# A change to a kernel

A Trainium2 kernel in Tile for eight cores. Each change is traced through the code before it is run; then its result is given, and at the end why.

## The inputs

From the reference program:

~~~python
kernel_name = 'mk_hybrid_d1_jaxref_r8_f5436a'
~~~

The reference program's inputs, by name, type and shape, before any split over the cores:

~~~text
L0_attn_a_x: bfloat16 [1, 2048, 256]
L0_attn_a_w_q: bfloat16 [256, 256]
L0_attn_a_w_k: bfloat16 [256, 256]
L0_attn_a_w_v: bfloat16 [256, 256]
L0_attn_a_w_o: bfloat16 [256, 256]
L0_attn_b_weight_qkv: bfloat16 [768, 256]
L0_attn_b_weight_out: bfloat16 [256, 256]
L0_ffn_SU_ug: bfloat16 [256]
L0_ffn_SU_dp: bfloat16 [1024]
L0_ffn_Wscale_ug: bfloat16 [2048]
L0_ffn_Wscale_dp: bfloat16 [256]
L0_ffn_W_up: bfloat16 [1024, 256]
L0_ffn_W_gate: bfloat16 [1024, 256]
L0_ffn_W_down: bfloat16 [256, 1024]
~~~

## The kernel

This version passes the check below.

~~~python
import numpy as np
import ml_dtypes
from contextlib import ExitStack
import concourse.bass as bass
import concourse.tile as tile
from concourse import mybir
bf = mybir.dt.bfloat16
f32 = mybir.dt.float32
ACT = mybir.ActivationFunctionType
OP = mybir.AluOpType
ET = mybir.EngineType
ALL = ("core_a", "core_b", "hbm")
GROUPS = [list(range(8))]
EPS = 1e-5
SMAX = 78.0
KW = 544
def input_shard_spec():
    return {
        "L0_ffn_W_up": (ALL, None),
        "L0_ffn_W_gate": (ALL, None),
        "L0_ffn_W_down": (ALL, None),
        "L0_ffn_Wscale_dp": (ALL,),
        "L0_attn_b_weight_out": (ALL, None),
    }
def _hadamard(n):
    h = np.array([[1.0]])
    while h.shape[0] < n:
        h = np.block([[h, h], [h, -h]])
    return h
def kernel(tc, ins, outs):
    nc = tc.nc
    out = outs[0]
    x = ins["L0_attn_a_x"]
    b16 = ml_dtypes.bfloat16
    ctab_np = np.zeros((128, 384 + 64 + 128), np.float32)
    ctab_np[:, 448:576] = np.kron(np.eye(8), np.ones((16, 16)))
    ctab_np[:, 0:128] = np.eye(128)
    ctab_np[:, 128:256] = _hadamard(128)
    ctab_np[:, 256:384] = -_hadamard(128)
    for r in range(2):
        for i in range(16):
            ctab_np[64 * r + i, 384 + np.arange(4) * 16 + i] = 1.0
    ctab = nc.inline_tensor(ctab_np.astype(b16), name="ctab")
    h8_np = np.einsum("ab,po->pbao", _hadamard(8), np.eye(32) / 32).reshape(32, 2048)
    h8tab = nc.inline_tensor(h8_np.astype(b16), name="h8tab")
    m4_np = np.stack([((np.arange(128) // 16) % 4 == m) * 1.0 for m in range(4)], 1).astype(np.float32)
    eyetab = nc.inline_tensor(np.eye(128, dtype=np.float32), name="eyetab")
    m4tab = nc.inline_tensor(m4_np, name="m4tab")
    kktab = nc.inline_tensor(np.arange(1024, dtype=np.float32)[None, :], name="kktab")
    qtok_np = (8 * np.arange(128)[None, :, None] + np.arange(8)[:, None, None]).astype(np.float32)
    qtab = nc.inline_tensor(qtok_np, name="qtab")
    mt_np = np.zeros((8, 128, 128), np.float32)
    for c in range(8):
        for r in range(2):
            for i in range(16):
                mt_np[c, 64 * r + i, :] = np.where(8 * i + c - np.arange(128) >= 0, 0.0, -30000.0)
    mtab = nc.inline_tensor(mt_np.astype(b16), name="mtab")
    pid = nc.sync.partition_id()
    with ExitStack() as st:
        cp = st.enter_context(tc.sbuf_pool(name="cp", bufs=1))
        wp = st.enter_context(tc.sbuf_pool(name="wp", bufs=3))
        pps = st.enter_context(tc.psum_pool(name="pps", bufs=2))
        ppa = st.enter_context(tc.psum_pool(name="ppa", bufs=1))
        ppm = st.enter_context(tc.psum_pool(name="ppm", bufs=1))
        turn = [0, None]
        def mm_tile(shape, dtype=f32):
            turn[0] ^= 1
            return ppm.tile(shape, dtype, name="mm", tag="mm%d" % (turn[0] if turn[1] is None else turn[1]))
        ct = cp.tile([128, 576], bf, name="ct")
        m4 = cp.tile([128, 4], f32, name="m4")
        mT = cp.tile([128, 128], bf, name="mT")
        xo = cp.tile([128, 2, 256], bf, name="xo")
        xa_ = cp.tile([128, 256], bf, name="xa_")
        xr = cp.tile([128, 256], bf, name="xr")
        xs = [cp.tile([128, 256], bf, name="x%d" % g) for g in range(2)]
        wq = cp.tile([128, 2, 256], bf, name="wq")
        wk = cp.tile([128, 2, 256], bf, name="wk")
        wv = cp.tile([128, 2, 256], bf, name="wv")
        wo = cp.tile([128, 2, 256], bf, name="wo")
        def wview(name):
            return ins[name].rearrange("(c p) f -> p c f", p=128)
        def chunk_view(lo):
            return x[0, lo:lo + 1024, :].rearrange("(e p) d -> e p d", p=128)[bass.ds(pid, 1), :, :].rearrange("e p d -> p (e d)")
        nc.scalar.dma_start(out=xs[0][:], in_=x[0, 0:128, :])
        xov = x[0].rearrange("(h i e) d -> i h e d", h=2, e=8)
        nc.sync.dma_start(out=xo[:], in_=xov[:, :, bass.ds(pid, 1), :].rearrange("i h e d -> i h (e d)"))
        nc.scalar.dma_start(out=ct[:], in_=ctab[:, :])
        nc.sync.dma_start(out=xa_[:], in_=chunk_view(0))
        nc.scalar.dma_start(out=wk[:], in_=wview("L0_attn_a_w_k"))
        nc.sync.dma_start(out=wq[:], in_=wview("L0_attn_a_w_q"))
        nc.scalar.dma_start(out=wv[:], in_=wview("L0_attn_a_w_v"))
        nc.sync.dma_start(out=mT[:], in_=mtab[bass.ds(pid, 1), :, :].rearrange("e p f -> p (e f)"))
        nc.sync.dma_start(out=xs[1][:], in_=x[0, 128:256, :])
        nc.sync.dma_start(out=xr[:], in_=chunk_view(1024))
        wu = cp.tile([128, 2, 256], bf, name="wu")
        wd = cp.tile([32, 1024], bf, name="wd")
        wob = cp.tile([32, 256], bf, name="wob")
        h8 = cp.tile([32, 2048], bf, name="h8")
        wvb = cp.tile([128, 2, 256], bf, name="wvb")
        wsc = cp.tile([128, 2], bf, name="wsc")
        wsd = cp.tile([32, 1], bf, name="wsd")
        su = cp.tile([128, 2], bf, name="su")
        sdp = cp.tile([128, 8], bf, name="sdp")
        nc.gpsimd.dma_start(out=m4[:], in_=m4tab[:, :])
        eye32 = cp.tile([128, 128], f32, name="eye32")
        nc.sync.dma_start(out=wu[:, 0, :], in_=ins["L0_ffn_W_up"][:, :])
        nc.sync.dma_start(out=wu[:, 1, :], in_=ins["L0_ffn_W_gate"][:, :])
        nc.sync.dma_start(out=wd[:], in_=ins["L0_ffn_W_down"][:, :])
        nc.sync.dma_start(out=h8[:], in_=h8tab[:, :])
        nc.sync.dma_start(out=wob[:], in_=ins["L0_attn_b_weight_out"][:, :])
        nc.sync.dma_start(out=wvb[:], in_=ins["L0_attn_b_weight_qkv"].rearrange("(t c p) e -> t p c e", t=3, p=128)[2])
        with nc.allow_non_contiguous_dma(reason="small scale vectors"):
            nc.sync.dma_start(out=wsc[:], in_=ins["L0_ffn_Wscale_ug"].rearrange("(g c p) -> p g c", g=2, c=8)[:, :, bass.ds(pid, 1)].rearrange("p g c -> p (g c)"))
            nc.sync.dma_start(out=wsd[:], in_=ins["L0_ffn_Wscale_dp"].rearrange("(p f) -> p f", f=1))
            nc.sync.dma_start(out=su[:], in_=ins["L0_ffn_SU_ug"].rearrange("(c p) -> p c", p=128))
            nc.sync.dma_start(out=sdp[:], in_=ins["L0_ffn_SU_dp"].rearrange("(c p) -> p c", p=128))
        nc.sync.dma_start(out=wo[:], in_=wview("L0_attn_a_w_o"))
        nc.sync.dma_start(out=eye32[:], in_=eyetab[:, :])
        ident = ct[:, 0:128]
        Hm = ct[:, 128:256]
        Hn = ct[:, 256:384]
        same_head = ct[:, 448:576]
        irep = ct[:, 384:448].rearrange("p (m q) -> p m q", m=4)
        nhalf = cp.tile([128, 4], f32, name="nhalf")
        warm = cp.tile([128, 512], bf, name="warm")
        every = cp.tile([128, 8, 832], bf, name="every")
        kvl = [cp.tile([128, KW], bf, name="kv%d" % j) for j in range(2)]
        kvs = [cp.tile([128, KW], bf, name="kvs%d" % j) for j in range(2)]
        kvr = [cp.tile([128, 8 * KW], bf, name="kvr%d" % j) for j in range(2)]
        qm = [[cp.tile([128, 4, 128], bf, name="qm%d%d" % (h, g)) for g in range(2)] for h in range(2)]
        OW = [264, 256]
        og = [cp.tile([128, 8, OW[b]], bf, name="og%d" % b) for b in range(2)]
        bmax = cp.tile([128, 4], f32, name="bmax")
        rr = cp.tile([128, 2], f32, name="rr")
        sr = cp.tile([128, 2, 128], bf, name="sr")
        qs, qy, ql = ([cp.tile([128, 2, 128], bf, name="%s%d" % (n, h)) for h in range(2)] for n in ("qs", "qy", "ql"))
        def kv_of(j):
            return (kvl[j], 0) if j < 2 else (kvr[j // 8], (j % 8) * KW)
        def kt(j, r, hg):
            t, o = kv_of(j)
            return t[64 * r:64 * r + 64, o + hg * 128:o + (hg + 1) * 128]
        def vaug(j, h):
            t, o = kv_of(j)
            return t[:, o + 256 + 17 * h:o + 288 + 17 * h]
        cols = [0]
        def mm(o, **kw):
            cols[0] += int(np.prod(o.shape[1:]))
            nc.tensor.matmul(o, **kw)
        def tr(o, i, idn):
            cols[0] += 128
            nc.tensor.transpose(o, i, idn)
        def ln_stats(src, mv):
            s6 = wp.tile([128, 6], f32, name="s6")
            nc.vector.bn_stats(s6[:], src)
            nc.vector.bn_aggr(mv, s6[:])
        def ln_rstd(mv, rs, n):
            ve = wp.tile([128, 4], f32, name="ve")
            nc.gpsimd.tensor_scalar(ve[:, 0:n], mv[:, 0:n, 1], EPS, 1.0, op0=OP.add, op1=OP.mult)
            nc.gpsimd.tensor_tensor(rs[:, 0:n], ve[:, 0:n], nhalf[:, 0:n], op=OP.pow)
        def norm_dve(dst, src, mv, rs, i):
            nc.vector.tensor_scalar(dst, src, mv[:, i, 0:1], rs[:, i:i + 1], op0=OP.subtract, op1=OP.mult)
        def transposes(src):
            pt = mm_tile([128, 2, 128], bf)
            for c in range(2):
                tr(pt[:, c, :], src[:, c * 128:(c + 1) * 128], ident)
            return pt
        def kv_mm(xnT, pk, pv):
            for hg in range(2):
                for c in range(2):
                    mm(pk[:, hg * 128:(hg + 1) * 128], lhsT=wk[:, c, hg * 128:(hg + 1) * 128], rhs=xnT[:, c, :], start=(c == 0), stop=(c == 1))
            for c in range(2):
                mm(pv, lhsT=xnT[:, c, :], rhs=wv[:, c, :], start=(c == 0), stop=(c == 1))
        acc = [ppa.tile([128, 4, 128], f32, name="acc%d" % b, tag="acc%d" % b) for b in range(2)]
        first = [[True] * 4, [True] * 4]
        def make_sets(b, j):
            n = 128 - max(0, 16 * (j - 8 * b))
            return [(b, j, (0,)), (b, j, (1,))] if n > 64 else [(b, j, (0, 1))]
        def emit_scores(s):
            b, j, hgs = s
            jd = j - 8 * b
            q0 = max(0, 16 * jd)
            n = 128 - q0
            ps = pps.tile([128, 2, 512], f32, name="ps", tag="ps")
            for hi, hg in enumerate(hgs):
                ov = [ps[:, r, hi * 4 * n:(hi + 1) * 4 * n].rearrange("p (m q) -> p m q", m=4) for r in range(2)]
                for r in range(2):
                    nc.tensor.matmul(ov[r], lhsT=kt(j, r, hg), rhs=qm[b][hg][64 * r:64 * r + 64, :, q0:128], start=True, stop=(jd < 0))
                if jd >= 0:
                    for r in range(2):
                        nc.tensor.matmul(ov[r][:, :, 0:16], lhsT=mT[64 * r:64 * r + 64, :], rhs=irep[64 * r:64 * r + 64, :, :], start=False, stop=True)
            w = len(hgs) * 4 * n
            pt = wp.tile([128, 2, 512], bf, name="pt", tag="pt", bufs=4)
            nc.scalar.activation(pt[:, :, 0:w], ps[:, :, 0:w], ACT.Exp)
            return pt
        def emit_pv(s, pt, last):
            b, j, hgs = s
            q0 = max(0, 16 * (j - 8 * b))
            n = 128 - q0
            for hi, hg in enumerate(hgs):
                for r in range(2):
                    for m in range(4):
                        h = hg * 8 + r * 4 + m
                        o = (hi * 4 + m) * n
                        nc.tensor.matmul(acc[b][32 * m:32 * m + 32, hg * 2 + r, q0:128], lhsT=vaug(j, h), rhs=pt[:, r, o:o + n],
                                         start=first[b][m], stop=last, skip_group_check=True, tile_position=(0, 32 * m))
                        first[b][m] = False
        def fill(s, n):
            b, j, hgs = s
            hg = hgs[-1]
            while n > 0:
                w = 2 if n > 128 else 1
                n -= 256
                nc.tensor.matmul(acc[b][0:32, hg * 2:hg * 2 + w, :], lhsT=warm[:, 0:32], rhs=warm[:, 0:w * 128], start=False, stop=False,
                                 skip_group_check=True, tile_position=(0, 0))
        done = set()
        xnk = {}
        def ones(dst):
            nc.gpsimd.memset(dst[:, 256:528].rearrange("p (h a) -> p h a", a=17)[:, :, 16:17], 1.0)
            nc.gpsimd.memset(dst[:, 528:KW], 1.0)
        def src_of(j):
            return {"a": xa_, "r": xr, 0: xs[0], 1: xs[1]}[j][:]
        def act_mean(src, nm):
            junk = wp.tile([128, 256], bf, name="junk")
            nc.scalar.activation(junk[:], src, ACT.Copy, scale=-1.0 / 256, accum_out=nm)
        def act_var(src, nm, ss):
            junk = wp.tile([128, 256], bf, name="junk")
            nc.scalar.activation(junk[:], src, ACT.Square, bias=nm, accum_out=ss)
        def rstd_ss(ss, rs):
            ve = wp.tile([128, 1], f32, name="ves")
            nc.gpsimd.tensor_scalar(ve[:], ss, 1.0 / 256, EPS, op0=OP.mult, op1=OP.add)
            nc.gpsimd.tensor_tensor(rs, ve[:], nhalf[:, 0:1], op=OP.pow)
        def norm_nm(eng, dst, src, nm, rs):
            eng.tensor_scalar(dst, src, nm, rs, op0=OP.add, op1=OP.mult)
        def chunk_T(j):
            pt = transposes(xnk[j])
            xnT = wp.tile([128, 2, 128], bf, name="xnTk")
            nc.vector.tensor_copy(xnT[:], pt[:])
            xnk[j] = xnT
        def v_evac(eng, dst, pk):
            eng(dst[:, 256:528].rearrange("p (h a) -> p h a", a=17)[:, :, 0:16], pk[:, 256:512].rearrange("p (h a) -> p h a", a=16))
        def chunk_KV(j, act=False):
            dst = {"a": kvs[0], "r": kvs[1], 1: kvl[1]}[j]
            if act:
                pk = pps.tile([128, 512], f32, name="ps", tag="ps")
            else:
                pk = mm_tile([128, 512])
            kv_mm(xnk[j], pk[:, 0:256], pk[:, 256:512])
            ev = (lambda o, i: nc.scalar.activation(o, i, ACT.Copy)) if act else nc.vector.tensor_copy
            ev(dst[:, 0:256], pk[:, 0:256])
            v_evac(ev, dst, pk)
            done.add(j)
        def bcast(dst, src):
            with tc.collective(replica_groups=GROUPS, shared_outs=[dst], sems=1) as cc:
                (recv,) = cc.sems
                inc = cc.remote_dma_broadcast_einops(dst, src, remote_sem=recv, repeat="R p f -> S p R f")
                cc.wait_inc(recv, inc, acquire=[dst])
        def share_kv(i):
            bcast(kvr[i][:].rearrange("p (r f) -> p r f", r=8), kvs[i][:])
            done.update(range(max(2, 8 * i), 8 * i + 8))
        def q_ln(h):
            mv = wp.tile([128, 1, 2], f32, name="mvq")
            rs = wp.tile([128, 1], f32, name="rsq")
            ln_stats(xo[:, h, :], mv[:, 0, :])
            ln_rstd(mv, rs, 1)
            return mv, rs
        def q_bound(h, g, yb):
            mm(yb[:, g, :], lhsT=sr[:, g, :], rhs=qy[h][:, g, :], start=True, stop=True, skip_group_check=True)
        def q_limit(h, g, yb):
            nc.vector.scalar_tensor_tensor(ql[h][:, g, :], yb[:, g, :], SMAX * SMAX / 256, qs[h][:, g, :], op0=OP.is_le, op1=OP.mult)
        def q_variants(h, g, ms):
            for m in ms:
                nc.vector.tensor_scalar(qm[h][g][:, m, :], ql[h][:, g, :], m4[:, m:m + 1], None, op0=OP.mult)
        def q_flag():
            for h in range(2):
                yb = mm_tile([128, 2, 128])
                for g in range(2):
                    q_bound(h, g, yb)
                nc.vector.tensor_reduce(bmax[:, 2 * h:2 * h + 2], yb[:], axis=mybir.AxisListType.X, op=OP.max)
        def q_mm(xnT, outs_):
            for hg in range(2):
                for c in range(2):
                    mm(outs_[hg], lhsT=wq[:, c, hg * 128:(hg + 1) * 128], rhs=xnT[:, c, :], start=(c == 0), stop=(c == 1))
        def gen_weights():
            wsh = cp.tile([128, 832], bf, name="wsh")
            dg = wp.tile([128, 2, 128], bf, name="dg")
            wscf = wp.tile([128, 2], f32, name="wscf")
            suf = wp.tile([128, 2], f32, name="suf")
            wsdf = wp.tile([32, 1], f32, name="wsdf")
            dgd = wp.tile([32, 2048], bf, name="dgd")
            nc.vector.tensor_copy(wscf[:], wsc[:])
            nc.vector.tensor_scalar(suf[:], su[:], 1.0 / 16, None, op0=OP.mult)
            nc.vector.tensor_copy(wsdf[:], wsd[:])
            for g in range(2):
                nc.vector.tensor_scalar(dg[:, g, :], ident, wscf[:, g:g + 1], None, op0=OP.mult)
            yield
            nc.vector.tensor_scalar(dgd[:], h8[:], wsdf[:, 0:1], None, op0=OP.mult)
            pt = mm_tile([128, 2, 2, 128])
            for g in range(2):
                for hf in range(2):
                    mm(pt[:, g, hf, :], lhsT=wu[:, g, hf * 128:(hf + 1) * 128], rhs=dg[:, g, :], start=True, stop=True)
            T = wp.tile([128, 2, 2, 128], bf, name="Tug")
            nc.vector.tensor_copy(T[:], pt[:])
            yield
            ph = mm_tile([128, 2, 2, 128])
            for hf in range(2):
                mm(ph[:, :, hf, :], lhsT=Hm, rhs=T[:, :, 0, :], start=True, stop=False)
                mm(ph[:, :, hf, :], lhsT=(Hm if hf == 0 else Hn), rhs=T[:, :, 1, :], start=False, stop=True)
            wug = wsh[:, 0:512].rearrange("p (g h i) -> p g h i", g=2, h=2)
            for hf in range(2):
                nc.vector.tensor_scalar(wug[:, :, hf, :], ph[:, :, hf, :], suf[:, hf:hf + 1], None, op0=OP.mult)
            yield
            pd = mm_tile([128, 8, 32])
            for bb in range(8):
                mm(pd[:], lhsT=wd[:, bb * 128:(bb + 1) * 128], rhs=dgd[:, bb * 256:(bb + 1) * 256], start=(bb == 0), stop=(bb == 7))
            cur = wp.tile([128, 8, 32], bf, name="bf0")
            nc.vector.tensor_copy(cur[:], pd[:])
            yield
            pw = mm_tile([128, 2, 32])
            for c in range(2):
                mm(pw[:, c, :], lhsT=wob[:, c * 128:(c + 1) * 128], rhs=ident[0:32, 0:32], start=True, stop=True)
            wobT = wp.tile([128, 2, 32], bf, name="wobT")
            nc.vector.tensor_copy(wobT[:], pw[:])
            yield
            pw2 = mm_tile([128, 2, 32])
            for eh in range(2):
                for c in range(2):
                    mm(pw2[:, eh, :], lhsT=wvb[:, c, eh * 128:(eh + 1) * 128], rhs=wobT[:, c, :], start=(c == 0), stop=(c == 1))
            nc.vector.tensor_copy(wsh[:, 768:832].rearrange("p (a o) -> p a o", a=2), pw2[:])
            yield
            pd2 = mm_tile([128, 8, 32])
            mm(pd2[:], lhsT=Hm, rhs=cur[:], start=True, stop=True)
            nc.vector.tensor_tensor(wsh[:, 512:768].rearrange("p (a o) -> p a o", a=8), pd2[:], sdp[:, :, None].broadcast_to([128, 8, 32]), op=OP.mult)
            yield
            bcast(every[:], wsh[:])
            done.add("w")
            yield
            q_flag()
        ftile = [None]
        def keep(t2, n):
            if t2:
                for _ in range(n):
                    mm(ftile[0][:], lhsT=warm[:, 0:128], rhs=warm[:], start=True, stop=True)
        def lnT(src, t2, n, scale=True):
            mv = wp.tile([128, 1, 2], f32, name="mvt")
            rs = wp.tile([128, 1], f32, name="rst")
            ln_stats(src, mv[:, 0, :])
            keep(t2, n)
            ln_rstd(mv, rs, 1)
            yield
            xn = wp.tile([128, 256], bf, name="xnt")
            if scale:
                norm_dve(xn[:], src, mv, rs, 0)
            else:
                nc.vector.tensor_scalar(xn[:], src, mv[:, 0, 0:1], None, op0=OP.subtract)
                xb = wp.tile([128, 256], f32, name="xb")
                nc.vector.tensor_copy(xb[:], src)
                rs = (rs, xb)
            yield
            pt = transposes(xn)
            xT = wp.tile([128, 2, 128], bf, name="xTt")
            nc.vector.tensor_copy(xT[:], pt[:])
            keep(t2, 1)
            yield
            return xT, rs
        def gu(pg, pu, u0, w, xT):
            for o, base in ((pg, 256), (pu, 0)):
                for i in range(w):
                    for c in range(2):
                        mm(o[:, i, :], lhsT=every[:, u0 + i, base + c * 128:base + (c + 1) * 128], rhs=xT[:, c, :], start=(c == 0), stop=(c == 1))
        def ffn(src, py, first, t2, n):
            xT, _ = yield from lnT(src, t2, n)
            a = wp.tile([128, 8, 128], bf, name="a_ffn")
            def down(i):
                mm(py, lhsT=a[:, i, :], rhs=every[:, :, 512 + i * 32:512 + (i + 1) * 32], start=(first and i == 0), stop=(i == 7), skip_group_check=True)
            if not t2:
                for u in range(2):
                    pg, pu = mm_tile([128, 4, 128]), mm_tile([128, 4, 128])
                    gu(pg, pu, u * 4, 4, xT)
                    th = wp.tile([128, 4, 128], f32, name="th")
                    sg = wp.tile([128, 4, 128], f32, name="sg")
                    nc.scalar.activation(th[:], pg[:], ACT.Tanh, scale=0.5)
                    yield
                    nc.vector.scalar_tensor_tensor(sg[:], th[:], 1.0, pg[:], op0=OP.add, op1=OP.mult)
                    nc.vector.scalar_tensor_tensor(a[:, u * 4:u * 4 + 4, :], sg[:], 0.5, pu[:], op0=OP.mult, op1=OP.mult)
                    yield
                for i in range(8):
                    down(i)
            else:
                for u0, w in ((0, 2), (2, 2), (4, 2), (6, 1), (7, 1)):
                    if u0 == 4:
                        ps = ppa.tile([128, 2, 2, 128], f32, name="gu", tag="acc1")
                    else:
                        ps = pps.tile([128, 2, 2, 128], f32, name="ps", tag="ps")
                    pg, pu = ps[:, 0, 0:w, :], ps[:, 1, 0:w, :]
                    gu(pg, pu, u0, w, xT)
                    sg = wp.tile([128, 2, 128], bf, name="sgs")
                    nc.scalar.activation(sg[:, 0:w, :], pg, ACT.Silu)
                    nc.vector.tensor_tensor(a[:, u0:u0 + w, :], sg[:, 0:w, :], pu, op=OP.mult)
                for i in range(8):
                    down(i)
            yield
        def residual(b):
            res = ppa.tile([128, 256], f32, name="res", tag="acc0")
            mm(res[:], lhsT=ident, rhs=xo[:, b, :], start=True, stop=False, skip_group_check=True)
            return res
        def attn_out(b, t2):
            oc = wp.tile([128, 4, 128], bf, name="oc")
            if t2:
                for s in range(2):
                    nc.scalar.activation(oc[:, 2 * s:2 * s + 2, :], acc[b][:, 2 * s:2 * s + 2, :], ACT.Copy)
                nc.scalar.activation(nhalf[:, 3:4], nhalf[:, 2:3], ACT.Silu)
                turn[1] = 1
                ftile[0] = ppm.tile([128, 512], f32, name="fill", tag="mm0")
                keep(t2, 1)
            else:
                nc.vector.tensor_copy(oc[:], acc[b][:])
            yield
            res = residual(b)
            pt = mm_tile([128, 16, 32], bf)
            for s in range(4):
                tr(pt[:, 4 * s:4 * s + 4, :].rearrange("p a b -> p (a b)"), oc[:, s, :], ident)
            rec = wp.tile([128, 16], f32, name="rec")
            nc.vector.reciprocal(rec[:], pt[:, :, 16])
            on = wp.tile([128, 256], bf, name="on")
            nc.vector.tensor_tensor(on[:].rearrange("p (h d) -> p h d", d=16), pt[:, :, 0:16], rec[:, :, None].broadcast_to([128, 16, 16]), op=OP.mult)
            keep(t2, 2)
            yield
            return on, res
        def gen_tail(b, on=None):
            t2 = b == 1 and on is None
            res = None
            if on is None:
                on, res = yield from attn_out(b, t2)
            if res is None:
                res = residual(b)
            pt = transposes(on)
            onT = wp.tile([128, 2, 128], bf, name="onT")
            nc.vector.tensor_copy(onT[:], pt[:])
            keep(t2, 1)
            yield
            for c in range(2):
                mm(res[:], lhsT=onT[:, c, :], rhs=wo[:, c, :], start=False, stop=(c == 1), skip_group_check=True)
            yield
            yield from ffn(res[:], res[:], False, t2, 6)
            xT, (rs, xb) = yield from lnT(res[:], t2, 3, scale=False)
            py = mm_tile([128, 256])
            for c in range(2):
                mm(py[:], lhsT=xT[:, c, :], rhs=every[:, :, 768 + c * 32:768 + (c + 1) * 32], start=(c == 0), stop=(c == 1))
            xc = wp.tile([128, 256], f32, name="xc")
            nc.vector.scalar_tensor_tensor(xc[:], py[:], rs[:, 0:1], xb[:], op0=OP.mult, op1=OP.add)
            yield
            py = ppa.tile([128, 256], f32, name="py", tag="acc0")
            yield from ffn(xc[:], py[:], True, t2, 7)
            xd = wp.tile([128, OW[b]], bf, name="xd%d" % b)
            nc.vector.tensor_tensor(xd[:, 0:256], py[:], xc[:], op=OP.add)
            if b == 0:
                nc.vector.tensor_reduce(xd[:, 256:257], bmax[:], axis=mybir.AxisListType.X, op=OP.max)
                nc.vector.memset(xd[:, 257:264], 0.0)
            bcast(og[b][:], xd[:])
            nc.sync.dma_start(out=out[0].rearrange("(h i e) d -> h i e d", h=2, e=8)[b], in_=og[b][:, :, 0:256])
        with tc.manual_schedule(engines={ET.PE, ET.Activation, ET.DVE, ET.Pool}):
            nc.vector.memset(warm[:], 0.0)
            nc.gpsimd.memset(nhalf[:], -0.5)
            for j in range(2):
                ones(kvl[j])
                ones(kvs[j])
            def warmup(n):
                for _ in range(n):
                    nc.tensor.matmul(acc[1][:].rearrange("p a b -> p (a b)"), lhsT=warm[:, 0:128], rhs=warm[:], start=True, stop=True)
            one = lambda n: wp.tile([128, 1], f32, name=n)
            nm, ss, rs = ({j: cp.tile([128, 1], f32, name="%s_%s" % (n, j)) for j in ("q1", "a", 1, "r")} for n in ("nm", "ss", "rs"))
            xn0 = wp.tile([128, 256], bf, name="xn0")
            xq = [wp.tile([128, 256], bf, name="xq%d" % h) for h in range(2)]
            xT0 = wp.tile([128, 2, 128], bf, name="xT0")
            xTq = [wp.tile([128, 2, 128], bf, name="xTq%d" % h) for h in range(2)]
            for j in ("a", 1, "r"):
                xnk[j] = cp.tile([128, 256], bf, name="xnk_%s" % j)
            ybs = [acc[0], acc[1]]
            mv0, rs0 = wp.tile([128, 1, 2], f32, name="mv0"), one("rs0")
            warmup(7)
            ln_stats(src_of(0), mv0[:, 0, :])
            ln_rstd(mv0, rs0, 1)
            mq0, rq0 = q_ln(0)
            norm_dve(xn0[:], src_of(0), mv0, rs0, 0)
            pg = mm_tile([128, 2, 128])
            for g in range(2):
                for c in range(2):
                    mm(pg[:, g, :], lhsT=wk[:, c, g * 128:(g + 1) * 128], rhs=wk[:, c, g * 128:(g + 1) * 128], start=(c == 0), stop=(c == 1))
            ga = wp.tile([128, 2, 128], bf, name="ga")
            gj = wp.tile([128, 2, 128], bf, name="gj")
            act_mean(xo[:, 1, :], nm["q1"][:])
            nc.scalar.activation(ga[:], pg[:], ACT.Abs)
            act_var(xo[:, 1, :], nm["q1"][:], ss["q1"][:])
            rstd_ss(ss["q1"][:], rs["q1"][:])
            for g in range(2):
                nc.vector.scalar_tensor_tensor(gj[:, g, :], ga[:, g, :], 1.0, same_head, op0=OP.mult, op1=OP.mult, accum_out=rr[:, g:g + 1])
            warmup(2)
            pt0 = transposes(xn0)
            norm_dve(xq[0][:], xo[:, 0, :], mq0, rq0, 0)
            nc.vector.tensor_copy(xT0[:], pt0[:])
            act_mean(src_of("a"), nm["a"][:])
            act_var(src_of("a"), nm["a"][:], ss["a"][:])
            rstd_ss(ss["a"][:], rs["a"][:])
            norm_nm(nc.gpsimd, xnk["a"][:], src_of("a"), nm["a"][:], rs["a"][:])
            ptq = transposes(xq[0])
            pkv = pps.tile([128, 2, 512], f32, name="ps", tag="ps")
            kv_mm(xT0, pkv[:, 0, 0:256], pkv[:, 1, 0:256])
            nc.scalar.activation(kvl[0][:, 0:256], pkv[:, 0, 0:256], ACT.Copy)
            nc.scalar.activation(kvl[0][:, 256:528].rearrange("p (h a) -> p h a", a=17)[:, :, 0:16], pkv[:, 1, 0:256].rearrange("p (h a) -> p h a", a=16), ACT.Copy)
            nc.vector.tensor_copy(xTq[0][:], ptq[:])
            norm_nm(nc.vector, xq[1][:], xo[:, 1, :], nm["q1"][:], rs["q1"][:])
            for g in range(2):
                nc.vector.tensor_scalar(sr[:, g, :], same_head, rr[:, g:g + 1], None, op0=OP.mult)
            qp = mm_tile([128, 2, 128])
            q_mm(xTq[0], [qp[:, hg, :] for hg in range(2)])
            ptq = transposes(xq[1])
            nc.vector.tensor_scalar(qs[0][:], qp[:], 0.25, None, op0=OP.mult)
            nc.vector.tensor_tensor(qy[0][:], qs[0][:], qs[0][:], op=OP.mult)
            act_mean(src_of(1), nm[1][:])
            act_var(src_of(1), nm[1][:], ss[1][:])
            rstd_ss(ss[1][:], rs[1][:])
            norm_nm(nc.gpsimd, xnk[1][:], src_of(1), nm[1][:], rs[1][:])
            nc.vector.tensor_copy(xTq[1][:], ptq[:])
            warmup(1)
            pta = pps.tile([128, 2, 128], bf, name="ps", tag="ps")
            for c in range(2):
                tr(pta[:, c, :], xnk["a"][:, c * 128:(c + 1) * 128], ident)
            xnk["a"] = wp.tile([128, 2, 128], bf, name="xnTk")
            nc.scalar.activation(xnk["a"][:], pta[:], ACT.Copy)
            for g in range(2):
                q_bound(0, g, ybs[0])
            q_limit(0, 0, ybs[0])
            q_variants(0, 0, (0, 1, 2))
            nc.scalar.activation(qm[0][0][:, 3, :], ql[0][:, 0, :], ACT.Copy, scale=m4[:, 3:4])
            qp = mm_tile([128, 2, 128])
            q_mm(xTq[1], [qp[:, hg, :] for hg in range(2)])
            nc.scalar.activation(qs[1][:], qp[:], ACT.Copy, scale=0.25)
            nc.gpsimd.tensor_tensor(qy[1][:], qs[1][:], qs[1][:], op=OP.mult)
            chunk_KV("a", act=True)
            share_kv(0)
            q_limit(0, 1, ybs[0])
            q_variants(0, 1, range(4))
            done.update((0, "q0", "q1"))
            order = [(0, 0), (1, 0), (0, 1), (1, 1), (0, 2), (0, 3), (0, 4), (0, 5), (0, 6), (0, 7)]
            order += [(1, j) for j in range(2, 16)]
            sets = [s for o in order for s in make_sets(*o)]
            assert len(sets) % 2 == 0
            lastset = {b: max(i for i, s in enumerate(sets) if s[0] == b) for b in range(2)}
            pts = {}
            def scores(i):
                if i < len(sets):
                    assert {sets[i][1], "q%d" % sets[i][0]} <= done, sets[i]
                    pts[i] = emit_scores(sets[i])
            scores(0)
            chunk_T(1)
            for g in range(2):
                q_bound(1, g, ybs[1])
            scores(1)
            for g in range(2):
                q_limit(1, g, ybs[1])
                q_variants(1, g, range(4))
            chunk_KV(1)
            mvr = wp.tile([128, 1, 2], f32, name="mvr")
            ln_stats(src_of("r"), mvr[:, 0, :])
            ln_rstd(mvr, rs["r"], 1)
            norm_dve(xnk["r"][:], src_of("r"), mvr, rs["r"], 0)
            weights, tail0 = gen_weights(), gen_tail(0)
            for k in range(len(sets) // 2):
                i = 2 * k
                scores(i + 2)
                if i > lastset[0]:
                    next(tail0, None)
                scores(i + 3)
                cols[0] = 0
                for t in (i, i + 1):
                    emit_pv(sets[t], pts.pop(t), t == lastset[sets[t][0]])
                if k == 0:
                    chunk_T("r")
                elif k == 1:
                    chunk_KV("r")
                    share_kv(1)
                else:
                    next(weights, None)
                if i + 1 >= lastset[0]:
                    next(tail0, None)
                if i + 1 != lastset[sets[i + 1][0]]:
                    fill(sets[i + 1], (1024 if k < 3 else 384) - cols[0])
            print("tail0 steps left", sum(1 for _ in tail0))
            for _ in gen_tail(1):
                pass
            fl = cp.tile([128, 1], f32, name="fl")
            nc.vector.tensor_reduce(fl[:], og[0][:, :, 256], axis=mybir.AxisListType.X, op=OP.max)
            fls = cp.tile([128, 1], f32, name="fls")
            nc.vector.tensor_scalar(fls[:], fl[:], SMAX * SMAX / 256 * 0.98, None, op0=OP.is_gt)
            turn[1] = None
            pf = mm_tile([1, 128])
            nc.tensor.matmul(pf[:], lhsT=fls[:], rhs=eye32[:], start=True, stop=True)
            fl1 = cp.tile([1, 1], mybir.dt.int32, name="fl1")
            nc.vector.tensor_reduce(fl1[:], pf[:], axis=mybir.AxisListType.X, op=OP.max)
            redo = nc.values_load(fl1[0:1, 0:1], min_val=0, max_val=1)
        with tc.If(redo > 0):
            kk = cp.tile([128, 1024], f32, name="kk")
            nc.sync.dma_start(out=kk[:], in_=kktab[:, :].broadcast_to([128, 1024]))
            qt = cp.tile([128, 1], f32, name="qt")
            nc.sync.dma_start(out=qt[:], in_=qtab[bass.ds(pid, 1), :, :].rearrange("e p f -> p (e f)"))
            neg = cp.tile([128, 1024], f32, name="neg")
            nc.vector.tensor_scalar(neg[:], kk[:], qt[:], -1e30, op0=OP.is_gt, op1=OP.mult)
            for b in range(2):
                mv = wp.tile([128, 1, 2], f32, name="mvf")
                rs = wp.tile([128, 1], f32, name="rsf")
                ln_stats(xo[:, b, :], mv[:, 0, :])
                ln_rstd(mv, rs, 1)
                xn = wp.tile([128, 256], bf, name="xnf")
                norm_dve(xn[:], xo[:, b, :], mv, rs, 0)
                pt = transposes(xn)
                xT = wp.tile([128, 2, 128], bf, name="xTf")
                nc.vector.tensor_copy(xT[:], pt[:])
                qp = mm_tile([128, 2, 128])
                q_mm(xT, [qp[:, hg, :] for hg in range(2)])
                qf = wp.tile([128, 2, 128], bf, name="qf")
                nc.vector.tensor_scalar(qf[:], qp[:], 0.25, None, op0=OP.mult)
                on = cp.tile([128, 256], bf, name="onf%d" % b)
                nk = 8 * (b + 1)
                for h in range(16):
                    hg, r, m = h // 8, (h // 4) % 2, h % 4
                    qh = wp.tile([128, 128], bf, name="qh")
                    nc.vector.tensor_scalar(qh[:], qf[:, hg, :], m4[:, m:m + 1], None, op0=OP.mult)
                    ss = wp.tile([128, 2048], f32, name="ss", bufs=2)
                    for g in range(b + 1):
                        ps = pps.tile([128, 1024], f32, name="ps", tag="ps")
                        for j in range(8):
                            nc.tensor.matmul(ps[:, j * 128:(j + 1) * 128], lhsT=qh[64 * r:64 * r + 64, :], rhs=kt(8 * g + j, r, hg), start=True, stop=True)
                        if g == b:
                            nc.vector.tensor_tensor(ss[:, g * 1024:(g + 1) * 1024], ps[:], neg[:], op=OP.add)
                        else:
                            nc.vector.tensor_copy(ss[:, 0:1024], ps[:])
                    mx = wp.tile([128, 2], f32, name="mx")
                    nc.vector.tensor_reduce(mx[:, 0:1], ss[:, 0:nk * 128], axis=mybir.AxisListType.X, op=OP.max)
                    nc.vector.tensor_scalar(mx[:, 1:2], mx[:, 0:1], -1.0, None, op0=OP.mult)
                    pe = wp.tile([128, 2048], bf, name="pe", bufs=2)
                    nc.scalar.activation(pe[:, 0:nk * 128], ss[:, 0:nk * 128], ACT.Exp, bias=mx[:, 1:2])
                    po = ppa.tile([128, 17], f32, name="po", tag="acc1")
                    for g in range(b + 1):
                        pt = mm_tile([128, 8, 128], bf)
                        for j in range(8):
                            o = (8 * g + j) * 128
                            nc.tensor.transpose(pt[:, j, :], pe[:, o:o + 128], ident)
                        pT = wp.tile([128, 8, 128], bf, name="pT", bufs=2)
                        nc.vector.tensor_copy(pT[:], pt[:])
                        for j in range(8):
                            nc.tensor.matmul(po[:], lhsT=pT[:, j, :], rhs=vaug(8 * g + j, h)[:, 0:17], start=(g == 0 and j == 0), stop=(g == b and j == 7))
                    rc = wp.tile([128, 1], f32, name="rc")
                    nc.vector.reciprocal(rc[:], po[:, 16:17])
                    nc.vector.tensor_scalar(on[:, 16 * h:16 * h + 16], po[:, 0:16], rc[:], None, op0=OP.mult)
                for _ in gen_tail(b, on):
                    pass
~~~

## The check

Each version is built for the chip and then run in the instruction-level simulator with its race detector on. The run must end, and the outputs must be finite and agree with the reference within bounds. A version can fail by a data race, a semaphore race, a deadlock, NaN or inf, wrong values, a read of memory that it has not written, or a refusal by the build. The simulator fills memory that was never written with NaN and refuses most reads of bytes that still belong to an earlier tile. Tile gives a tile its slot at its first write; tiles of one tag take their slots in the order in which the code first writes them, while other ready work may be reordered; a deadlock over slots is found when the kernel is built. The race detector takes semaphore waits and drains, with what follows from them, as order. Queue order serves between TensorE's matmuls and transposes, except in the row-tile case below; on another engine it does not order a compute instruction's write after an earlier compute instruction's read, whatever the distance. It also counts as data races, when nothing orders them, two engines on one PSUM bank and 32-partition quadrant, reads included; two matmuls from different row tiles of one tiling mode into one bank and quadrant; and two Pool instructions in which different Q7 cores both read or both write the same 16 partitions, the cores being counted from each operand's start partition. A wait on an engine's compute instruction covers its earlier compute instructions. Most reads of SBUF or PSUM bytes last written under another tensor's name are refused, padding included.

## Change 1, to the kernel above

~~~diff
--- before.py
+++ after.py
@@ -574,13 +574,13 @@
                 cols[0] = 0
                 for t in (i, i + 1):
                     emit_pv(sets[t], pts.pop(t), t == lastset[sets[t][0]])
-                if k == 0:
+                for _ in range((0, 1, 2, 2, 2, 2)[k] if k < 6 else 0):
+                    next(weights, None)
+                if k == 5:
                     chunk_T("r")
-                elif k == 1:
+                elif k == 6:
                     chunk_KV("r")
                     share_kv(1)
-                else:
-                    next(weights, None)
                 if i + 1 >= lastset[0]:
                     next(tail0, None)
                 if i + 1 != lastset[sets[i + 1][0]]:
~~~

### Trace

1. The diff, line by line. The `if k == 0 / elif k == 1 / else` chain goes. For k < 6, `next(weights, None)` runs 0, 1, 2, 2, 2, 2 times. `chunk_T("r")` moves from k=0 to k=5; `chunk_KV("r")` and `share_kv(1)` move from k=1 to k=6. Touched: tags mm0/mm1, `xnTk`, `wsh`, `every`, `kvs[1]`, `kvr[1]`, `bmax`, the order of the broadcasts, and the `cols[0]` count used by `fill`. No new tile, shape or index appears.

2. Does the generator finish? The yields of `gen_weights` follow `dg`, `T`, `wug`, `cur`, `wobT`, the 768:832 part of `wsh`, the 512:768 part, and the broadcast: 8 yields. The ninth `next` runs `q_flag()`. The tuple sums to 0+1+2+2+2+2 = 9. After k=1 one step is done, after k=2 three, k=3 five, k=4 seven; k=5 runs the broadcast and `q_flag`. All nine run.

3. Are the sets ready in time? For b=0, j=0..3 gives two sets each and j=4..7 one each, with (1,0) and (1,1) giving two each: 8+4+4 = 16. For b=1, j=2..11 gives 20 and j=12..15 gives 4. The total is 40, so k runs 0..19. The first set with j=8 is 16 + 2·6 = 28, and `scores(28)` is called at k=13. `share_kv(1)` marks 8..15 at k=6. Sets with j in 2..7 need only `share_kv(0)`, before the loop, and j=1 needs `chunk_KV(1)`, also before it. The assertion holds, and the reads of `kvr[1]` follow its broadcast in the code.

4. `wsh` and `every`: all three column ranges, 0:512, 512:768 and 768:832, are written in steps 3, 7 and 6 of the generator, before `bcast(every[:], wsh[:])`. `every` is first read by `gu` in `ffn`. Since `lastset[0]` is 15, tail0 starts at k=7 and reaches `gu` at k=11. Writer precedes reader by more than before.

5. Can two generator steps in one trip deadlock on mm0/mm1, which have one buffer each? Every step writes its mm tile and traces the DVE evacuation before the next `mm_tile`: `T` copies `pt`, `wug` reads `ph`, `cur` copies `pd`, and so on. `q_flag` reduces each `yb` before continuing. A later tile on the same tag waits only for a DVE instruction already earlier in DVE's order. No cycle.

6. The tail holds `pg` and `pu` in both tags across a `yield`. Could another mm user land there? Weights now end at k=5 and chunk "r" at k=6, before tail0's first step at k=7. Nothing else in the loop takes an mm tile afterwards, so the overlap risk shrinks. The number of `mm_tile` calls before the tail is unchanged, hence the parity too.

7. `xnTk` has three buffers and three users: "a", 1 and "r". No slot reuse is needed. `xnk["r"]` is a `cp` tile normalised before the loop, so reading it at k=5 instead of k=0 is safe. `kvs[1]` still gets its ones from Pool and K/V from DVE before `share_kv(1)`.

8. `fill` changes count. At k=0 `cols[0]` is 0, so 1024/256 = 4 fills go into `acc[0]`, after `emit_pv` of sets 0 and 1 started quadrant 0. At k=1 they go into `acc[1]` after sets 2 and 3. `warm` is zero: the Trainium skill's PSUM page says a matmul without the first flag adds where the bit is set and overwrites where clear. Here the written columns have their bits set, so zero is added. At k=7 set 15 is `lastset[0]`, and `fill` is skipped.

9. Broadcast order becomes kv0, `every`, kv1, og0, og1 instead of kv0, kv1, `every`. Could cores disagree? k is a Python loop, identical on all eight, and each `bcast` has its own `sems=1` and waits on its own `recv`. Each core sends `every` before waiting for it. The internals of `tc.collective` are not printed; the same helper is merely called in another order.

10. `bmax` is written by `q_flag` at k=5 from `sr` and `qy`, both written before the loop, and read by tail0 later. The loads behind `wu`, `wd`, `wsc` and the rest sit ahead on the DMA queues without waits on the loop; earlier use can stall DVE, but not for ever.

11. Weighing: no fault found. The riskiest moved access is the score read of `kvr[1]` at k=13, closed by `share_kv(1)` at k=6; the reordered broadcasts carry the remaining doubt. The version is expected to pass.

Verdict before the run: it passes the check (chance of passing: 88 in 100).

### Result

The version passed the check.

## Why change 1 passed

A near version deadlocked:

~~~text
concourse.bass_interp.DeadlockException: Deadlock detected!
Tile mm_916 (needed by I-917, InstMatmult from kernel.py::148) is waiting for a slot of tag 'mm0' of pool 'ppm' (bufs=1); all of that tag's slots are held by mm_874.
If the tiles on a line above must be live at the same time, raise bufs= for their tag or give some of them another tag.
Core 0, ins I-918, InstMatmult from kernel.py::148 deadlocked waiting for instruction I-917, InstMatmult from kernel.py::148 to start in instruction I-918
Core 0, ins I-919, InstTensorReduce from kernel.py::278 deadlocked waiting for instruction I-917, InstMatmult from kernel.py::148 to complete in instruction I-919
[cut]
~~~

From that version to this one:

~~~diff
--- before.py
+++ after.py
@@ -575,4 +575,6 @@
                 for t in (i, i + 1):
                     emit_pv(sets[t], pts.pop(t), t == lastset[sets[t][0]])
+                for _ in range((0, 1, 2, 2, 2, 2)[k] if k < 6 else 0):
+                    next(weights, None)
                 if k == 5:
                     chunk_T("r")
@@ -580,6 +582,4 @@
                     chunk_KV("r")
                     share_kv(1)
-                elif k > 0:
-                    next(weights, None)
                 if i + 1 >= lastset[0]:
                     next(tail0, None)
~~~

The delicate place is the pair `pg, pu = mm_tile([128, 4, 128]), mm_tile([128, 4, 128])` in tail0's `ffn`. It fills both one-buffer tags, then yields after the Tanh. Its DVE readers, the `sg` and `a` instructions, are written only on tail0's next step.

`lastset[0]` is 15, so tail0 takes one step at k=7 and two per trip after that. The `pg`/`pu` step is its eighth, taken at k=11 before `emit_pv`.

In the near version `elif k > 0` skips k=5 and k=6, so `weights` advances at k=1 to 4 and k=7 to 11. Its ninth step, `q_flag()`, falls at k=11, between the two tail0 steps. Its `yb` matmul needs a held slot. Its reduce stands ahead of `sg` in DVE order under `manual_schedule`, so the slot is never freed. The message fits: a tag 'mm0' slot is held by mm_874 (likely `pg`), and an InstTensorReduce waits on the blocked matmul.

Here `(0, 1, 2, 2, 2, 2)[k]` runs all nine steps by k=5, and `chunk_KV("r")` ends at k=6. No other user of the tags is left in the loop when tail0 begins. The kernel before the change also escaped: its `q_flag()` came at k=10, one trip early.

The slot rule comes from the message; the order comes from the code.

On a chip. No chip run of this version is shown, and a pass in the simulator leaves that open.

The trace in hindsight. Step 6 decided it: weights end at k=5 and chunk "r" at k=6, before tail0's first step at k=7, and `pg`/`pu` hold both tags across a yield.

Step 6 also holds a false statement: "The number of `mm_tile` calls before the tail is unchanged, hence the parity too". Counting from the loop's start to tail0's first step, the kernel before the change made 7 calls (5 in six weights steps, 2 for chunk "r"). This version makes 10 (8 and 2), so the parity flips. That is harmless, since nothing interleaves with the pair.

Step 11 names the `kvr[1]` read as the riskiest access; the near run points to the mm tags instead.

The pass settles, for the simulator, step 9's doubt about the reordered broadcasts. Step 9 rested on unprinted internals of `tc.collective`.

To carry over. When generators that share one-buffer tags are rescheduled under a manual order, tabulate the trip of every step, and check that no other user of the tag falls between a step that leaves a tile live across a `yield` and the step that writes its last reader.
